# A change to a kernel

A Trainium2 kernel in raw Bass. Each change is traced through the code before it is run; then its result is given, and at the end why.

## The inputs

From the reference program:

~~~python
kernel_name = 'mk_adj_resnorm_d1_adj_r2_9131c3'
_drawn_inputs = setup_inputs
def setup_inputs(seed: int=0):
    np.random.seed(seed)
    _w = jnp.asarray
    def _rec_inputs():
        import jax
        import jax.numpy as jnp
        _gk = jax.random.key(seed)
        x = -0.0005963 + 1.001 * jax.random.normal(jax.random.fold_in(_gk, 1), (2048, 256), jnp.float32)
        _a = jax.random.bernoulli(jax.random.fold_in(_gk, 2), 0.00390625, (2048, 2048))
        _af = _a.astype(jnp.float32)
        adj = _af
        return (x, adj)
    x, adj = _rec_inputs()
    def _L0_gnn_setup():
        import jax, jax.numpy as jnp
        import numpy as np
        N = 3072
        D_IN = 256
        D_OUT = 256
        DENSITY = 0.005
        key = jax.random.key(seed)
        ks = jax.random.split(key, 12)
        x = jax.random.normal(ks[0], (N, D_IN), dtype=jnp.float32)
        adj_a = (jax.random.uniform(ks[1], (N, N)) < DENSITY).astype(jnp.float32)
        adj_b = (jax.random.uniform(ks[2], (N, N)) < DENSITY).astype(jnp.float32)
        W_sa = jax.random.normal(ks[3], (D_IN, D_OUT), dtype=jnp.float32) * (1.414 / np.sqrt(D_IN + D_OUT))
        a_sa = jax.random.normal(ks[4], (1, 2 * D_OUT), dtype=jnp.float32) * (1.414 / np.sqrt(1 + 2 * D_OUT))
        stdv = 1.0 / np.sqrt(D_OUT)
        W_gcnb = jax.random.uniform(ks[5], (D_IN, D_OUT), minval=-stdv, maxval=stdv, dtype=jnp.float32)
        b_gcnb = jax.random.uniform(ks[6], (D_OUT,), minval=-stdv, maxval=stdv, dtype=jnp.float32)
        s = 1.0 / np.sqrt(2 * D_IN)
        Wa = jax.random.uniform(ks[7], (1, 2 * D_IN), minval=-s, maxval=s, dtype=jnp.float32)
        ba = jax.random.uniform(ks[8], (1,), minval=-s, maxval=s, dtype=jnp.float32)
        Wb = jax.random.uniform(ks[9], (1, 2 * D_IN), minval=-s, maxval=s, dtype=jnp.float32)
        bb = jax.random.uniform(ks[10], (1,), minval=-s, maxval=s, dtype=jnp.float32)
        return {'x': x, 'adj_a': adj_a, 'adj_b': adj_b, 'W_sa': W_sa, 'a_sa': a_sa, 'W_gcnb': W_gcnb, 'b_gcnb': b_gcnb, 'Wa': Wa, 'ba': ba, 'Wb': Wb, 'bb': bb}
    _L0_gnn_all = _L0_gnn_setup()
    _L0_gnn_in = {k: v for k, v in _L0_gnn_all.items() if k in ('W_sa', 'a_sa', 'W_gcnb', 'b_gcnb', 'Wa', 'ba', 'Wb', 'bb')}
    del _L0_gnn_all
    return {'x': x, 'adj': adj, 'L0_gnn_W_sa': _L0_gnn_in['W_sa'], 'L0_gnn_a_sa': _L0_gnn_in['a_sa'], 'L0_gnn_W_gcnb': _L0_gnn_in['W_gcnb'], 'L0_gnn_b_gcnb': _L0_gnn_in['b_gcnb'], 'L0_gnn_Wa': _L0_gnn_in['Wa'], 'L0_gnn_ba': _L0_gnn_in['ba'], 'L0_gnn_Wb': _L0_gnn_in['Wb'], 'L0_gnn_bb': _L0_gnn_in['bb']}
def setup_inputs(seed=0):
    import zlib
    import numpy as np
    out = dict(_drawn_inputs(seed))
    spreads = {}
    factors = {'L0_gnn_a_sa': 2.762, 'L0_gnn_b_gcnb': 8.0, 'L0_gnn_Wa': 2.769}
    for name, (base, spread) in spreads.items():
        noise = np.random.default_rng([zlib.crc32(name.encode()), seed]).standard_normal(out[name].shape)
        drawn = base * np.exp(spread * noise) if base else spread * noise
        out[name] = jnp.asarray(drawn.astype(out[name].dtype))
    for name, factor in factors.items():
        out[name] = (out[name] * factor).astype(out[name].dtype)
    return out
~~~

## The kernel

This version passes the check below. Parts that the changes do not touch are left out, as marked.

~~~python
from contextlib import ExitStack
import concourse.bass as bass
from concourse import mybir
P = 128
F32 = mybir.dt.float32
BF16 = mybir.dt.bfloat16
FP16 = mybir.dt.float16
I32 = mybir.dt.int32
ALU = mybir.AluOpType
ACT = mybir.ActivationFunctionType
AX_X = mybir.AxisListType.X
SLOPE = 0.01
DEN_EPS = 1e-5
LN_EPS = 1e-5
EXP_ROOM = 80.0
ROW_SIZE = 8192.0
EXPONENT = 0x7F800000
CHUNK_BLOCKS = 2
GROUP = 4
def build(nc, x, adj, w_sa, a_sa, w_gcnb, b_gcnb, wa, ba, wb, bb, out):
    n, d = x.shape
    T = n // P
    KH = d // P
    CI = CHUNK_BLOCKS * P
    CHUNKS = n // CI
    GROUPS = T // GROUP
    RC = d + 4
    MC = d + 2
    FROM_G, FROM_H = 0, 1
    S_LEFT, S_RIGHT = d + 2, d + 3
    LOOP_PAIRS = (CHUNKS - 2) // 2
    MATS = 3
# ... lines 33 to 35 left out
    with ExitStack() as ctx:
        def sb(name, shape, dt):
            return ctx.enter_context(nc.sbuf_tensor(name, shape, dt))
        def sem(name):
            return ctx.enter_context(nc.semaphore(name))
        x_sb = sb("x_sb", [P, T, d], F32)
        adj_raw = sb("adj_raw", [P, 2, CHUNK_BLOCKS, n], F32)
# ... lines 43 to 49 left out
        xT = sb("xT", [P, 2, d], F32)
# ... lines 51 to 86 left out
        y_out = sb("y_out", [P, 2, d], F32)
        a_bc = y[:, :, :].rearrange("p b d -> p (b d)")
        a_prod = mix[:, 0, :]
        tp_bank = [ctx.enter_context(nc.psum_tensor(f"tp_bank{i}", [P, 512], F32)) for i in range(2)]
        sums = ctx.enter_context(nc.psum_tensor("sums", [P, 2 * MATS, 512], F32))
        acc = [sums[:, i, :] for i in range(2 * MATS)]
        proj_bank = [acc[1], acc[2]]
        adj0_bank, s_bank = acc[4], acc[5]
        w_loaded = sem("w_loaded")
        w_sa_loaded = sem("w_sa_loaded")
        a_loaded = sem("a_loaded")
        small_loaded = sem("small_loaded")
        x_loaded = [sem(f"x_loaded{g}") for g in range(GROUPS)]
        adj_loaded = [sem(f"adj_loaded{i}") for i in range(2)]
        consts_zeroed = sem("consts_zeroed")
# ... lines 102 to 108 left out
        xT_ready = sem("xT_ready")
# ... lines 110 to 120 left out
        s_row_ready = sem("s_row_ready")
        adjT_in_psum = sem("adjT_in_psum")
        a_ready = sem("a_ready")
        ac_ready = sem("ac_ready")
        b_ready = sem("b_ready")
        c_ready = sem("c_ready")
        a_sums_ready = sem("a_sums_ready")
        sums_ready = sem("sums_ready")
        sums_read = sem("sums_read")
# ... lines 130 to 143 left out
        rstd_ready = sem("rstd_ready")
        out_ready = sem("out_ready")
        out_stored = [sem(f"out_stored{b}") for b in range(2)]
        def adj_bf16(par, b, t):
            words = adj_raw[:, par, b, :].bitcast(BF16).rearrange("p (m two) -> p m two", two=2)
            return words[:, t * P:(t + 1) * P, 1]
        def is_first(c):
            return isinstance(c, int) and c == 0
        def tp_slot(bank, u):
            return bank[:, :].bitcast(BF16)[:, u * CI:(u + 1) * CI]
        block = ctx.enter_context(nc.Block())
        @block.sync
        def _(sp):
            def load_adj(c, par):
                for b in range(CHUNK_BLOCKS):
                    sp.dma_start(adj_raw[:, par, b, :], adj_v[bass.ds(c * CHUNK_BLOCKS + b, 1), :, :]
                                 .rearrange("q p m -> p (q m)")).then_inc(adj_loaded[par], 16)
            def store_chunk(c):
                for b in range(CHUNK_BLOCKS):
                    sp.wait_ge(out_ready, c * CHUNK_BLOCKS + b + 1)
                    sp.dma_start(out_v[bass.ds(c * CHUNK_BLOCKS + b, 1), :, :].rearrange("q p d -> p (q d)"),
                                 y_out[:, b, :]).then_inc(out_stored[b], 16)
            def step(c, par, load):
                if load:
                    sp.wait_ge(adjT_in_psum, (c + 2) * GROUPS)
                    load_adj(c + 3, 1 - par)
                store_chunk(c)
            def load_x(t0, t1, done):
                sp.dma_start(x_sb[:, t0:t1, :], x_v[:, t0:t1, :]).then_inc(done, 16)
            load_x(0, 1, row0_loaded)
            sp.dma_start(w_all[:, FROM_G, :, 0:d], w_gcnb.rearrange("(k p) n -> p k n", p=P)).then_inc(w_loaded, 16)
            sp.dma_start(w_all[:, FROM_H, :, 0:d], w_sa.rearrange("(k p) n -> p k n", p=P)).then_inc(w_sa_loaded, 16)
            sp.dma_start(a_bc, a_sa[0, :].partition_broadcast(P)).then_inc(a_loaded, 16)
            load_x(1, GROUP, x_loaded[0])
            for g in range(1, GROUPS):
                load_x(g * GROUP, (g + 1) * GROUP, x_loaded[g])
            load_adj(0, 0)
            load_adj(1, 1)
            sp.wait_ge(adjT_in_psum, GROUPS)
            load_adj(2, 0)
            with sp.Fori(0, (CHUNKS - 4) // 2) as k:
                for par in range(2):
                    step(2 * k + par, par, True)
            for c in range(CHUNKS - 4, CHUNKS):
                step(c, c % 2, c + 3 < CHUNKS)
            for b in range(CHUNK_BLOCKS):
                sp.wait_ge(out_stored[b], 16 * CHUNKS)
        @block.tensor
        def _(pe):
            pe.wait_ge(consts_ready, 2)
            def transpose_x(t):
                if t == 0:
                    pe.wait_ge(row0_loaded, 16)
                elif t % GROUP == 0 or t == 1:
                    pe.wait_ge(x_loaded[t // GROUP], 16)
                if t >= 2:
                    pe.wait_ge(xT_ready, t - 1)
                for k in range(KH):
                    mm = nc.tensor.transpose(tp_bank[t % 2][:, k * P:(k + 1) * P],
                                             x_sb[:, t, k * P:(k + 1) * P], ident_f[:, :])
                mm.then_inc(xT_in_psum, 1)
            def project(t):
                pe.wait_ge(xT_ready, t + 1)
                for part in (FROM_G, FROM_H):
                    if t:
                        pe.wait_ge(proj_ready, 2 * t - 1 + part)
                    for k in range(KH):
                        mm = nc.tensor.matmul(proj_bank[part][:, 0:RC], xT[:, t % 2, k * P:(k + 1) * P],
                                              w_all[:, part, k, :], start=(k == 0), stop=(k == KH - 1))
                    mm.then_inc(proj_in_psum, 1)
            def spread_s_left(t):
                if t % GROUP == 0 and t:
                    pe.wait_ge(s_row_ready, t // GROUP)
                for k in range(KH):
                    mm = nc.tensor.matmul(s_bank[:, (t % GROUP) * P:(t % GROUP + 1) * P], w_left[:, k, :],
                                          xT[:, t % 2, k * P:(k + 1) * P], start=(k == 0), stop=(k == KH - 1))
                mm.then_inc(s_row_in_psum, 1)
            def transpose_group(c, par, rnd, g, bank):
                if g == 0:
                    pe.wait_ge(adj_loaded[par], 16 * CHUNK_BLOCKS * rnd)
                for u in range(GROUP):
                    for b in range(CHUNK_BLOCKS):
                        mm = nc.tensor.transpose(tp_slot(bank, u)[:, b * P:(b + 1) * P],
                                                 adj_bf16(par, b, g * GROUP + u), ident_b[:, :])
                mm.then_inc(adjT_in_psum, 1)
            def products_a(g):
                pe.wait_ge(a_ready, g + 1)
                for t in range(g * GROUP, (g + 1) * GROUP):
                    pe.wait_ge(high_ready[0], t + 1)
                    pe.wait_ge(low_ready[0], t + 1)
                    for b in range(CHUNK_BLOCKS):
                        for half in range(2):
                            mm = nc.tensor.matmul(acc[b * MATS][:, 0:MC], left[:, 0, 0, t, b * P:(b + 1) * P],
                                                  right[:, 0, t, half, :], start=(t == 0 and half == 0),
                                                  stop=(t == T - 1 and half == 1))
                if g == GROUPS - 1:
                    mm.then_inc(a_sums_ready, CHUNK_BLOCKS)
            transpose_x(0)
            pe.wait_ge(w_loaded, 16 * 3)
            pe.wait_ge(pad_ready, 1)
            for t in range(T):
                if t + 1 < T:
                    transpose_x(t + 1)
                if t == 0:
                    pe.wait_ge(w_vecs_ready, 2 * KH)
                project(t)
                if t == 0:
                    pe.wait_ge(w_left_ready, KH)
                spread_s_left(t)
                if t % GROUP == 0 and t:
                    g = t // GROUP - 1
                    if g:
                        products_a(g - 1)
                        pe.wait_ge(ac_ready, g)
                    transpose_group(0, 0, 1, g, adj0_bank)
            pe.wait_ge(ac_ready, GROUPS - 1)
            transpose_group(0, 0, 1, GROUPS - 1, adj0_bank)
            products_a(GROUPS - 2)
            products_a(GROUPS - 1)
            def product(c, par, b, m, first):
                for t in range(T):
                    g = t // GROUP
                    if b == 0 and t % GROUP == 0:
                        pe.wait_ge((a_ready, b_ready, c_ready)[m], c * GROUPS + g + 1)
                    if first:
                        pe.wait_ge(high_ready[m], t + 1)
                        pe.wait_ge(low_ready[m], t + 1)
                    for half in range(2):
                        mm = nc.tensor.matmul(acc[b * MATS + m][:, 0:MC],
                                              left[:, par, m, t, b * P:(b + 1) * P],
                                              right[:, m, t, half, :],
                                              start=(t == 0 and half == 0), stop=(t == T - 1 and half == 1))
                if m == 0:
                    mm.then_inc(a_sums_ready, 1)
                if m == MATS - 1:
                    mm.then_inc(sums_ready, 1)
            def next_group(k, par, g):
                pe.wait_ge(ac_ready, (2 * k + par + 1) * GROUPS + g - 1)
                transpose_group(2 * k + par + 1, 1 - par, k + par + 1, g, tp_bank[g % 2])
            def step(k, par, nxt):
                c = 2 * k + par
                for b in range(CHUNK_BLOCKS):
                    for m in range(MATS):
                        if nxt and b * MATS + m < GROUPS:
                            next_group(k, par, b * MATS + m)
                        if m == 0:
                            pe.wait_ge(sums_read, c * CHUNK_BLOCKS + b - 1)
                        product(c, par, b, m, False)
            pe.wait_ge(proj_ready, 2 * T)
            pe.wait_ge(s_row_ready, GROUPS)
            next_group(0, 0, 0)
            next_group(0, 0, 1)
            for m in (1, 2):
                for b in range(CHUNK_BLOCKS):
                    product(0, 0, b, m, b == 0)
                    if m == 1:
                        next_group(0, 0, 2 + b)
            for m in range(MATS):
                for b in range(CHUNK_BLOCKS):
                    if m == 0:
                        pe.wait_ge(sums_read, b + 1)
                    product(1, 1, b, m, False)
                    if m * CHUNK_BLOCKS + b < GROUPS:
                        next_group(0, 1, m * CHUNK_BLOCKS + b)
            with pe.Fori(1, LOOP_PAIRS) as k:
                for par in range(2):
                    step(k, par, True)
            step(LOOP_PAIRS, 0, True)
            step(LOOP_PAIRS, 1, False)
        @block.scalar
        def _(act):
            for col, row in ((d, wa), (d + 1, wb)):
                act.dma_start(w_all[:, :, :, col:col + 1],
                              row.rearrange("a (s k p) -> p s k a", p=P, k=KH),
                              allow_slow_non_contiguous=True).then_inc(w_loaded, 16)
            act.dma_start(b_bc[:, :], b_gcnb.partition_broadcast(P)).then_inc(small_loaded, 16)
            act.dma_start(gate_b[:, 0:1], ba.partition_broadcast(P)).then_inc(small_loaded, 16)
            act.dma_start(gate_b[:, 1:2], bb.partition_broadcast(P)).then_inc(small_loaded, 16)
            def copy_xT(t):
                act.wait_ge(xT_in_psum, t + 1)
                if t >= 2:
                    act.wait_ge(s_row_in_psum, t - 1)
                nc.scalar.activation(xT[:, t % 2, :], tp_bank[t % 2][:, 0:d], ACT.Copy).then_inc(xT_ready, 1)
            def copy_proj(t):
                for part in (FROM_G, FROM_H):
                    act.wait_ge(proj_in_psum, 2 * t + part + 1)
                    nc.scalar.activation(proj[:, t, part, :], proj_bank[part][:, 0:RC],
                                         ACT.Copy).then_inc(proj_ready, 1)
            def exps(g):
                ts = slice(g * GROUP, (g + 1) * GROUP)
                act.wait_ge(clip_ready, g + 1)
                nc.scalar.activation(p_raw[:, ts], s_clip[:, ts, 1], ACT.Exp, scale=-1.0)
                nc.scalar.activation(p_top[:, ts], s_clip[:, ts, 1], ACT.Exp, scale=-1.0)
                nc.scalar.activation(q_raw[:, ts], proj[:, ts, FROM_H, S_RIGHT], ACT.Exp,
                                     scale=-SLOPE).then_inc(exps_ready, 1)
            def high_a(t):
                act.wait_ge(scale_a_ready, 1)
                nc.scalar.activation(right[:, 0, t, 0, :], proj[:, t, FROM_G, 0:MC], ACT.Copy,
                                     scale=scale[:, 0, t:t + 1]).then_inc(high_ready[0], 1)
            def copy_a(par, t, bank):
                return nc.scalar.activation(left[:, par, 0, t, :], tp_slot(bank, t % GROUP), ACT.Copy,
                                            scale=row_pow[:, t:t + 1])
            def copy_ac(par, t, bank):
                return nc.scalar.activation(left[:, par, 2, t, :], tp_slot(bank, t % GROUP), ACT.Copy,
                                            scale=left_c[:, t:t + 1])
            def copy_a_first(t):
                g = t // GROUP
                act.wait_ge(scale_a_ready, 2)
                act.wait_ge(scale_bc_ready, g + 1)
                act.wait_ge(adjT_in_psum, g + 1)
                a, ac = copy_a(0, t, adj0_bank), copy_ac(0, t, adj0_bank)
                if t % GROUP == GROUP - 1:
                    a.then_inc(a_ready, 1)
                    ac.then_inc(ac_ready, 1)
            def copy_s_row(g):
                act.wait_ge(s_row_in_psum, (g + 1) * GROUP)
                nc.scalar.activation(s_left_row[:, g * 512:(g + 1) * 512], s_bank, ACT.Copy).then_inc(s_row_ready, 1)
            def after(g, u):
                if u == 0:
                    exps(g)
                high_a(g * GROUP + u)
                if u > 0:
                    copy_a_first(g * GROUP + u - 1)
                if u == GROUP - 1:
                    copy_a_first(g * GROUP + u)
            copy_xT(0)
            for t in range(T):
                if t + 1 < T:
                    copy_xT(t + 1)
                copy_proj(t)
                if t % GROUP == GROUP - 1:
                    copy_s_row(t // GROUP)
                if t >= GROUP:
                    after(t // GROUP - 1, t % GROUP)
            for u in range(GROUP):
                after(GROUPS - 1, u)
            nc.scalar.activation(u_raw[:, 0, :], s_clip[:, :, 0], ACT.Exp, scale=-1.0)
            nc.scalar.activation(u_raw[:, 1, :], proj[:, :, FROM_H, S_LEFT], ACT.Exp, scale=-SLOPE).then_inc(u_ready, 1)
            def copy_group(c, par, g, recycled):
                if g == 0 and recycled:
                    act.wait_ge(sums_ready, (c - 1) * CHUNK_BLOCKS)
                act.wait_ge(adjT_in_psum, c * GROUPS + g + 1)
                for u in range(GROUP):
                    a = copy_a(par, g * GROUP + u, tp_bank[g % 2])
                a.then_inc(a_ready, 1)
                for u in range(GROUP):
                    ac = copy_ac(par, g * GROUP + u, tp_bank[g % 2])
                ac.then_inc(ac_ready, 1)
            def gate_ab(c, b):
                q = c * CHUNK_BLOCKS + b
                act.wait_ge(z_ready, q + 1)
                nc.scalar.activation(attn[:, b, :], z[:, b, :], ACT.Sigmoid).then_inc(attn_ready, 1)
                act.wait_ge(attn_ready, q + 1)
                nc.scalar.activation(xb[:, b, :], xb[:, b, :], ACT.Copy,
                                     scale=attn[:, b, 1:2]).then_inc(xb_gated_ready, 1)
            def squash(c, b):
                q = c * CHUNK_BLOCKS + b
                act.wait_ge(sums_read, q + 1)
                nc.scalar.activation(mix[:, b, :], mix[:, b, :], ACT.Sigmoid).then_inc(sig_ready, 1)
            def step(c, par, nxt, recycled=True):
                if nxt:
                    copy_group(c + 1, 1 - par, 0, recycled)
                gate_ab(c, 0)
                if nxt:
                    for g in range(1, GROUPS):
                        copy_group(c + 1, 1 - par, g, recycled)
                squash(c, 0)
                gate_ab(c, 1)
                squash(c, 1)
            for g in range(GROUPS):
                copy_group(1, 1, g, False)
            for b in range(CHUNK_BLOCKS):
                gate_ab(0, b)
            for b in range(CHUNK_BLOCKS):
                squash(0, b)
            for g in range(GROUPS):
                copy_group(2, 0, g, True)
            for b in range(CHUNK_BLOCKS):
                gate_ab(1, b)
            for b in range(CHUNK_BLOCKS):
                squash(1, b)
            with act.Fori(1, LOOP_PAIRS) as k:
                for par in range(2):
                    step(2 * k + par, par, True)
            step(CHUNKS - 2, 0, True)
            step(CHUNKS - 1, 1, False)
        @block.vector
        def _(dve):
# ... lines 432 to 450 left out
            nc.vector.tensor_reduce(w_max[:, 0:1], w_all[:, :, :, 0:d + 2].rearrange("p s k c -> p (s k) c"),
                                    mybir.AxisListType.XY, ALU.max, apply_absolute_value=True).then_inc(w_max_part, 1)
            steps = [0]
            def settled(op):
                steps[0] += 1
                op.then_inc(cols, 1)
                dve.wait_ge(cols, steps[0])
            dve.wait_ge(row0_loaded, 16)
            for g in range(GROUPS):
                dve.wait_ge(x_loaded[g], 16)
                op = nc.vector.tensor_reduce(x_max[:, g * GROUP:(g + 1) * GROUP],
                                             x_sb[:, g * GROUP:(g + 1) * GROUP, :], AX_X, ALU.max,
                                             apply_absolute_value=True)
            dve.wait_ge(w_max_ready, 1)
            settled(op)
            settled(nc.vector.tensor_scalar(row_bound[:, :], x_max[:, :], w_max[:, 1:2], float(d), ALU.mult, ALU.mult))
            settled(nc.vector.tensor_scalar(row_top[:, :], row_bound[:, :], 1.0, None, ALU.max))
            settled(nc.vector.tensor_scalar(row_inv[:, :].bitcast(I32), row_top[:, :].bitcast(I32),
                                            EXPONENT, EXPONENT, ALU.bitwise_and, ALU.bitwise_xor))
            nc.vector.tensor_scalar(scale[:, 0, :], row_inv[:, :], ROW_SIZE / 2, None,
                                    ALU.mult).then_inc(scale_a_ready, 1)
            nc.vector.tensor_scalar(row_pow[:, :].bitcast(I32), row_top[:, :].bitcast(I32), EXPONENT, None,
                                    ALU.bitwise_and).then_inc(scale_a_ready, 1)
            def columns(g):
                t0, t1 = g * GROUP, (g + 1) * GROUP
                dve.wait_ge(proj_ready, 2 * t1)
                nc.vector.tensor_scalar(s_clip[:, t0:t1, :], proj[:, t0:t1, FROM_H, S_LEFT:S_RIGHT + 1],
                                        -EXP_ROOM, EXP_ROOM, ALU.max, ALU.min).then_inc(clip_ready, 1)
                nc.vector.tensor_scalar(s_neg[:, t0:t1], proj[:, t0:t1, FROM_H, S_RIGHT], -1.0, None, ALU.mult)
                dve.wait_ge(scale_a_ready, 2)
                dve.wait_ge(exps_ready, g + 1)
                settled(nc.vector.reciprocal(p_rec[:, t0:t1], p_top[:, t0:t1]))
                settled(nc.vector.tensor_tensor(p_rest[:, t0:t1], p_raw[:, t0:t1], p_rec[:, t0:t1], ALU.mult))
                nc.vector.tensor_tensor(left_c[:, t0:t1], row_pow[:, t0:t1], p_top[:, t0:t1], ALU.mult)
                nc.vector.tensor_tensor(scale[:, 1, t0:t1], q_raw[:, t0:t1], scale[:, 0, t0:t1], ALU.mult)
                nc.vector.tensor_tensor(scale[:, 2, t0:t1], p_rest[:, t0:t1], scale[:, 0, t0:t1],
                                        ALU.mult).then_inc(scale_bc_ready, 1)
                dve.wait_ge(scale_bc_ready, g + 1)
                settled(nc.vector.tensor_copy(right[:, 1:3, t0:t1, 0, d], scale[:, 1:3, t0:t1]))
                nc.vector.tensor_tensor(right[:, 1:3, t0:t1, 1, d], scale[:, 1:3, t0:t1],
                                        right[:, 1:3, t0:t1, 0, d], ALU.subtract)
            def low(m, t):
                part, width = (FROM_G, MC) if m == 0 else (FROM_H, d)
                dve.wait_ge(high_ready[m], t + 1)
                nc.vector.scalar_tensor_tensor(out=right[:, m, t, 1, 0:width], in0=proj[:, t, part, 0:width],
                                               scalar=scale[:, m, t:t + 1], in1=right[:, m, t, 0, 0:width],
                                               op0=ALU.mult, op1=ALU.subtract).then_inc(low_ready[m], 1)
            def gate(m, c, par, g, recycled=True):
                if g == 0 and recycled:
                    dve.wait_ge(sums_ready, (c - 1) * CHUNK_BLOCKS)
                dve.wait_ge(a_ready if m == 1 else ac_ready, c * GROUPS + g + 1)
                s_row = s_left_row[:, bass.ds(c * CI, CI)]
                for u in range(GROUP):
                    t = g * GROUP + u
                    op = nc.vector.scalar_tensor_tensor(out=left[:, par, m, t, :], in0=s_row,
                                                        scalar=s_neg[:, t:t + 1],
                                                        in1=left[:, par, 0 if m == 1 else 2, t, :],
                                                        op0=ALU.is_lt if m == 1 else ALU.is_ge, op1=ALU.mult)
                op.then_inc(b_ready if m == 1 else c_ready, 1)
            def from_a(c, b):
                q = c * CHUNK_BLOCKS + b
                acc_a = acc[b * MATS]
                dve.wait_ge(a_sums_ready, q + 1)
                gate_q = gate_x[:, bass.ds(q, 1), :].rearrange("p q s -> p (q s)")
                nc.vector.scalar_tensor_tensor(out=z[:, b, :], in0=acc_a[:, d:d + 2], scalar=1.0 / ROW_SIZE,
                                               in1=gate_q, op0=ALU.mult, op1=ALU.add)
                nc.vector.scalar_tensor_tensor(out=xb[:, b, :], in0=acc_a[:, 0:d], scalar=1.0 / ROW_SIZE,
                                               in1=b_bc[:, :], op0=ALU.mult, op1=ALU.add).then_inc(z_ready, 1)
            def from_bc(c, b):
                q = c * CHUNK_BLOCKS + b
                acc_b, acc_c = acc[b * MATS + 1], acc[b * MATS + 2]
                dve.wait_ge(sums_ready, q + 1)
                uv_q = uv[:, bass.ds(q, 1), :].rearrange("p q s -> p (q s)")
                nc.vector.tensor_tensor(den_b[:, b, :], acc_b[:, d:d + 1], uv_q[:, 1:2],
                                        ALU.mult).then_inc(den_b_ready, 1)
                dve.wait_ge(den_b_ready, q + 1)
                nc.vector.scalar_tensor_tensor(out=den[:, b, :], in0=acc_c[:, d:d + 1], scalar=uv_q[:, 0:1],
                                               in1=den_b[:, b, :], op0=ALU.mult, op1=ALU.add).then_inc(den_ready, 1)
                dve.wait_ge(den_ready, 2 * q + 1)
                nc.vector.tensor_scalar(den[:, b, :], den[:, b, :], DEN_EPS, None, ALU.add).then_inc(den_ready, 1)
                dve.wait_ge(den_ready, 2 * q + 2)
                nc.vector.reciprocal(rden[:, b, :], den[:, b, :]).then_inc(rden_ready, 1)
                dve.wait_ge(rden_ready, q + 1)
                dve.wait_ge(attn_ready, q + 1)
                nc.vector.tensor_scalar(alpha[:, b, :], uv_q, rden[:, b, :], attn[:, b, 0:1], ALU.mult,
                                        ALU.mult).then_inc(alpha_ready, 1)
                dve.wait_ge(alpha_ready, q + 1)
                dve.wait_ge(xb_gated_ready, q + 1)
                nc.vector.scalar_tensor_tensor(out=mix[:, b, :], in0=acc_b[:, 0:d], scalar=alpha[:, b, 1:2],
                                               in1=xb[:, b, :], op0=ALU.mult,
                                               op1=ALU.add).then_inc(mix_b_ready, 1)
                dve.wait_ge(mix_b_ready, q + 1)
                nc.vector.scalar_tensor_tensor(out=mix[:, b, :], in0=acc_c[:, 0:d], scalar=alpha[:, b, 0:1],
                                               in1=mix[:, b, :], op0=ALU.mult, op1=ALU.add).then_inc(sums_read, 1)
            def statistics(c, b):
                q = c * CHUNK_BLOCKS + b
                dve.wait_ge(y_ready, q + 1)
                nc.vector.bn_stats(stats[:, b, :], y[:, b, :]).then_inc(stats_ready, 1)
                if b > 0 or not is_first(c):
                    normalise(c, 0) if b else normalise(c - 1, 1)
                else:
                    dve.wait_ge(stats_ready, q + 1)
                nc.vector.bn_aggr(mean_var[:, b, :], stats[:, b, :]).then_inc(mean_var_ready, 1)
                dve.wait_ge(mean_var_ready, q + 1)
                nc.vector.tensor_scalar(var_eps[:, b, :], mean_var[:, b, 1:2], LN_EPS, None,
                                        ALU.add).then_inc(var_eps_ready, 1)
            def normalise(c, b, more=True):
                q = c * CHUNK_BLOCKS + b
                if more:
                    dve.wait_ge(stats_ready, q + 2)
                dve.wait_ge(rstd_ready, q + 1)
                if not is_first(c):
                    dve.wait_ge(out_stored[b], 16 * c)
                nc.vector.tensor_scalar(y_out[:, b, :], y[:, b, :], mean_var[:, b, 0:1], rstd[:, b, :],
                                        ALU.subtract, ALU.mult).then_inc(out_ready, 1)
            def step(c, par, nxt):
                def gates(g):
                    if nxt:
                        gate(1, c + 1, 1 - par, g)
                        gate(2, c + 1, 1 - par, g)
                gates(0)
                statistics(c - 1, 1)
                from_a(c, 0)
                gates(1)
                gates(2)
                from_bc(c, 0)
                gates(3)
                statistics(c, 0)
                from_a(c, 1)
                from_bc(c, 1)
            def lows(m, g):
                for t in range(g * GROUP, (g + 1) * GROUP):
                    low(m, t)
            nc.vector.memset(right[:, 1:3, :, :, d + 1:d + 2], 0.0)
            columns(0)
            columns(1)
            for m in range(MATS):
                lows(m, 0)
            dve.wait_ge(s_row_ready, 1)
            gate(1, 0, 0, 0, recycled=False)
            gate(2, 0, 0, 0, recycled=False)
            columns(2)
            for m in range(MATS):
                lows(m, 1)
            gate(1, 0, 0, 1)
            gate(2, 0, 0, 1)
            columns(3)
            lows(0, 2)
            lows(0, 3)
            for m in (1, 2):
                for g in (2, 3):
                    lows(m, g)
                    gate(m, 0, 0, g)
            dve.wait_ge(u_ready, 1)
            dve.wait_ge(small_loaded, 16 * 3)
            nc.vector.tensor_scalar(uv[:, :, :], u_raw[:, :, :].rearrange("p s t -> p t s"), 1.0 / ROW_SIZE, None,
                                    ALU.mult).then_inc(cols, 1)
            for s in range(2):
                nc.vector.tensor_scalar(gate_x[:, :, s:s + 1], proj[:, :, FROM_H, d + s:d + s + 1],
                                        gate_b[:, s:s + 1], None, ALU.add).then_inc(cols, 1)
            dve.wait_ge(cols, steps[0] + 3)
            dve.wait_ge(s_row_ready, GROUPS)
            from_a(0, 0)
            from_a(0, 1)
            for g in range(GROUPS):
                gate(1, 1, 1, g, recycled=False)
            from_bc(0, 0)
            gate(2, 1, 1, 0)
            statistics(0, 0)
            from_bc(0, 1)
            for g in range(1, GROUPS):
                gate(2, 1, 1, g)
            statistics(0, 1)
            gate(1, 2, 0, 0)
            gate(2, 2, 0, 0)
            from_a(1, 0)
            from_a(1, 1)
            for g in range(1, GROUPS):
                gate(1, 2, 0, g)
                gate(2, 2, 0, g)
            from_bc(1, 0)
            statistics(1, 0)
            from_bc(1, 1)
            with dve.Fori(1, LOOP_PAIRS) as k:
                for par in range(2):
                    step(2 * k + par, par, True)
            step(CHUNKS - 2, 0, True)
            step(CHUNKS - 1, 1, False)
            statistics(CHUNKS - 1, 1)
            normalise(CHUNKS - 1, 1, more=False)
        @block.gpsimd
        def _(pool):
# ... lines 643 to 649 left out
            def high(m, t):
                nc.gpsimd.tensor_tensor(right[:, m, t, 0, 0:d], proj[:, t, FROM_H, 0:d],
                                        scale[:, m, t:t + 1].to_broadcast([P, d]), ALU.mult).then_inc(high_ready[m], 1)
# ... lines 653 to 655 left out
            for g in range(GROUPS):
                pool.wait_ge(scale_bc_ready, g + 1)
                for m in (1, 2):
                    for t in range(g * GROUP, (g + 1) * GROUP):
                        high(m, t)
            def finish(c, b, recycled):
                q = c * CHUNK_BLOCKS + b
                pool.wait_ge(sig_ready, q + 1)
                if recycled:
                    pool.wait_ge(out_ready, q - 1)
                nc.gpsimd.tensor_tensor(y[:, b, :], x_sb[:, bass.ds(q, 1), :].rearrange("p q d -> p (q d)"),
                                        mix[:, b, :], ALU.add).then_inc(y_ready, 1)
                pool.wait_ge(var_eps_ready, q + 1)
                nc.gpsimd.tensor_tensor(rstd[:, b, :], var_eps[:, b, :], minus_half[:, :],
                                        ALU.pow).then_inc(rstd_ready, 1)
# ... lines 671 to 675 left out
_INS = ["x", "adj", "L0_gnn_W_sa", "L0_gnn_a_sa", "L0_gnn_W_gcnb", "L0_gnn_b_gcnb",
        "L0_gnn_Wa", "L0_gnn_ba", "L0_gnn_Wb", "L0_gnn_bb"]
def kernel(**inputs):
# ... lines 679 to 684 left out
    for name in _INS:
        a = _np.ascontiguousarray(inputs[name])
        arrays[f"in_{name}_dram"] = a
        args.append(nc.dram_tensor(f"in_{name}_dram", a.shape, _mybir.dt.from_np(a.dtype), kind="ExternalInput").ap())
    o = nc.dram_tensor("out_dram", tuple(inputs["x"].shape), _mybir.dt.float32, kind="ExternalOutput").ap()
# ... lines 690 to 693 left out
~~~

## The check

Each version is built for the chip and then run in the instruction-level simulator with its race detector on. The run must end, and the outputs must be finite and agree with the reference within bounds. A version can fail by a data race, a semaphore race, a deadlock, NaN or inf, wrong values, a read of memory that it has not written, or a refusal by the build. The simulator fills memory that was never written with NaN and refuses most reads of bytes that still belong to an earlier tile.

## Change 1, to the kernel above

~~~diff
--- before.py
+++ after.py
@@ -90,8 +90,10 @@
         tp_bank = [ctx.enter_context(nc.psum_tensor(f"tp_bank{i}", [P, 512], F32)) for i in range(2)]
         sums = ctx.enter_context(nc.psum_tensor("sums", [P, 2 * MATS, 512], F32))
         acc = [sums[:, i, :] for i in range(2 * MATS)]
+        x_bank = tp_bank[0]
         proj_bank = [acc[1], acc[2]]
-        adj0_bank, s_bank = acc[4], acc[5]
+        first_bank = [acc[4], tp_bank[1]]
+        s_bank = acc[5]
         w_loaded = sem("w_loaded")
         w_sa_loaded = sem("w_sa_loaded")
         a_loaded = sem("a_loaded")
@@ -147,6 +149,11 @@
         def adj_bf16(par, b, t):
             words = adj_raw[:, par, b, :].bitcast(BF16).rearrange("p (m two) -> p m two", two=2)
             return words[:, t * P:(t + 1) * P, 1]
+        def group_count(c, g):
+            return 2 * g + c + 1 if isinstance(c, int) and c < 2 else c * GROUPS + g + 1
+        def gate_count(c, g):
+            turns = [(0, 0), (1, 0), (0, 1), (1, 1), (0, 2), (0, 3), (1, 2), (1, 3)]
+            return turns.index((c, g)) + 1 if isinstance(c, int) and c < 2 else c * GROUPS + g + 1
         def is_first(c):
             return isinstance(c, int) and c == 0
         def tp_slot(bank, u):
@@ -179,7 +186,7 @@
                 load_x(g * GROUP, (g + 1) * GROUP, x_loaded[g])
             load_adj(0, 0)
             load_adj(1, 1)
-            sp.wait_ge(adjT_in_psum, GROUPS)
+            sp.wait_ge(adjT_in_psum, group_count(0, GROUPS - 1))
             load_adj(2, 0)
             with sp.Fori(0, (CHUNKS - 4) // 2) as k:
                 for par in range(2):
@@ -196,10 +203,10 @@
                     pe.wait_ge(row0_loaded, 16)
                 elif t % GROUP == 0 or t == 1:
                     pe.wait_ge(x_loaded[t // GROUP], 16)
-                if t >= 2:
-                    pe.wait_ge(xT_ready, t - 1)
+                if t:
+                    pe.wait_ge(xT_ready, t)
                 for k in range(KH):
-                    mm = nc.tensor.transpose(tp_bank[t % 2][:, k * P:(k + 1) * P],
+                    mm = nc.tensor.transpose(x_bank[:, k * P:(k + 1) * P],
                                              x_sb[:, t, k * P:(k + 1) * P], ident_f[:, :])
                 mm.then_inc(xT_in_psum, 1)
             def project(t):
@@ -227,7 +234,7 @@
                                                  adj_bf16(par, b, g * GROUP + u), ident_b[:, :])
                 mm.then_inc(adjT_in_psum, 1)
             def products_a(g):
-                pe.wait_ge(a_ready, g + 1)
+                pe.wait_ge(a_ready, group_count(0, g))
                 for t in range(g * GROUP, (g + 1) * GROUP):
                     pe.wait_ge(high_ready[0], t + 1)
                     pe.wait_ge(low_ready[0], t + 1)
@@ -238,6 +245,10 @@
                                                   stop=(t == T - 1 and half == 1))
                 if g == GROUPS - 1:
                     mm.then_inc(a_sums_ready, CHUNK_BLOCKS)
+            def first_group(c, g):
+                if g:
+                    pe.wait_ge(ac_ready, group_count(c, g - 1))
+                transpose_group(c, c, 1, g, first_bank[c])
             transpose_x(0)
             pe.wait_ge(w_loaded, 16 * 3)
             pe.wait_ge(pad_ready, 1)
@@ -250,21 +261,20 @@
                 if t == 0:
                     pe.wait_ge(w_left_ready, KH)
                 spread_s_left(t)
-                if t % GROUP == 0 and t:
-                    g = t // GROUP - 1
-                    if g:
-                        products_a(g - 1)
-                        pe.wait_ge(ac_ready, g)
-                    transpose_group(0, 0, 1, g, adj0_bank)
-            pe.wait_ge(ac_ready, GROUPS - 1)
-            transpose_group(0, 0, 1, GROUPS - 1, adj0_bank)
+                g = t // GROUP - 1
+                if g >= 0 and t % GROUP in (0, 2):
+                    first_group(t % GROUP // 2, g)
+                if g >= 1 and t % GROUP == 2:
+                    products_a(g - 1)
+            for c in range(2):
+                first_group(c, GROUPS - 1)
             products_a(GROUPS - 2)
             products_a(GROUPS - 1)
             def product(c, par, b, m, first):
                 for t in range(T):
                     g = t // GROUP
                     if b == 0 and t % GROUP == 0:
-                        pe.wait_ge((a_ready, b_ready, c_ready)[m], c * GROUPS + g + 1)
+                        pe.wait_ge((a_ready, b_ready, c_ready)[m], (gate_count if m else group_count)(c, g))
                     if first:
                         pe.wait_ge(high_ready[m], t + 1)
                         pe.wait_ge(low_ready[m], t + 1)
@@ -291,20 +301,10 @@
                         product(c, par, b, m, False)
             pe.wait_ge(proj_ready, 2 * T)
             pe.wait_ge(s_row_ready, GROUPS)
-            next_group(0, 0, 0)
-            next_group(0, 0, 1)
             for m in (1, 2):
                 for b in range(CHUNK_BLOCKS):
                     product(0, 0, b, m, b == 0)
-                    if m == 1:
-                        next_group(0, 0, 2 + b)
-            for m in range(MATS):
-                for b in range(CHUNK_BLOCKS):
-                    if m == 0:
-                        pe.wait_ge(sums_read, b + 1)
-                    product(1, 1, b, m, False)
-                    if m * CHUNK_BLOCKS + b < GROUPS:
-                        next_group(0, 1, m * CHUNK_BLOCKS + b)
+            step(0, 1, True)
             with pe.Fori(1, LOOP_PAIRS) as k:
                 for par in range(2):
                     step(k, par, True)
@@ -323,7 +323,7 @@
                 act.wait_ge(xT_in_psum, t + 1)
                 if t >= 2:
                     act.wait_ge(s_row_in_psum, t - 1)
-                nc.scalar.activation(xT[:, t % 2, :], tp_bank[t % 2][:, 0:d], ACT.Copy).then_inc(xT_ready, 1)
+                nc.scalar.activation(xT[:, t % 2, :], x_bank[:, 0:d], ACT.Copy).then_inc(xT_ready, 1)
             def copy_proj(t):
                 for part in (FROM_G, FROM_H):
                     act.wait_ge(proj_in_psum, 2 * t + part + 1)
@@ -346,12 +346,12 @@
             def copy_ac(par, t, bank):
                 return nc.scalar.activation(left[:, par, 2, t, :], tp_slot(bank, t % GROUP), ACT.Copy,
                                             scale=left_c[:, t:t + 1])
-            def copy_a_first(t):
+            def copy_first(c, t):
                 g = t // GROUP
                 act.wait_ge(scale_a_ready, 2)
                 act.wait_ge(scale_bc_ready, g + 1)
-                act.wait_ge(adjT_in_psum, g + 1)
-                a, ac = copy_a(0, t, adj0_bank), copy_ac(0, t, adj0_bank)
+                act.wait_ge(adjT_in_psum, group_count(c, g))
+                a, ac = copy_a(c, t, first_bank[c]), copy_ac(c, t, first_bank[c])
                 if t % GROUP == GROUP - 1:
                     a.then_inc(a_ready, 1)
                     ac.then_inc(ac_ready, 1)
@@ -359,13 +359,14 @@
                 act.wait_ge(s_row_in_psum, (g + 1) * GROUP)
                 nc.scalar.activation(s_left_row[:, g * 512:(g + 1) * 512], s_bank, ACT.Copy).then_inc(s_row_ready, 1)
             def after(g, u):
+                t0 = g * GROUP
                 if u == 0:
                     exps(g)
-                high_a(g * GROUP + u)
-                if u > 0:
-                    copy_a_first(g * GROUP + u - 1)
-                if u == GROUP - 1:
-                    copy_a_first(g * GROUP + u)
+                high_a(t0 + u)
+                first = {0: [(1, t0 - 2), (1, t0 - 1)] if g else [], 1: [(0, t0), (0, t0 + 1)],
+                         2: [(0, t0 + 2), (0, t0 + 3)], 3: [(1, t0), (1, t0 + 1)]}
+                for c, t in first[u]:
+                    copy_first(c, t)
             copy_xT(0)
             for t in range(T):
                 if t + 1 < T:
@@ -377,10 +378,12 @@
                     after(t // GROUP - 1, t % GROUP)
             for u in range(GROUP):
                 after(GROUPS - 1, u)
+            for t in (T - 2, T - 1):
+                copy_first(1, t)
             nc.scalar.activation(u_raw[:, 0, :], s_clip[:, :, 0], ACT.Exp, scale=-1.0)
             nc.scalar.activation(u_raw[:, 1, :], proj[:, :, FROM_H, S_LEFT], ACT.Exp, scale=-SLOPE).then_inc(u_ready, 1)
-            def copy_group(c, par, g, recycled):
-                if g == 0 and recycled:
+            def copy_group(c, par, g):
+                if g == 0:
                     act.wait_ge(sums_ready, (c - 1) * CHUNK_BLOCKS)
                 act.wait_ge(adjT_in_psum, c * GROUPS + g + 1)
                 for u in range(GROUP):
@@ -400,28 +403,21 @@
                 q = c * CHUNK_BLOCKS + b
                 act.wait_ge(sums_read, q + 1)
                 nc.scalar.activation(mix[:, b, :], mix[:, b, :], ACT.Sigmoid).then_inc(sig_ready, 1)
-            def step(c, par, nxt, recycled=True):
+            def step(c, par, nxt):
                 if nxt:
-                    copy_group(c + 1, 1 - par, 0, recycled)
+                    copy_group(c + 1, 1 - par, 0)
                 gate_ab(c, 0)
                 if nxt:
                     for g in range(1, GROUPS):
-                        copy_group(c + 1, 1 - par, g, recycled)
+                        copy_group(c + 1, 1 - par, g)
                 squash(c, 0)
                 gate_ab(c, 1)
                 squash(c, 1)
-            for g in range(GROUPS):
-                copy_group(1, 1, g, False)
             for b in range(CHUNK_BLOCKS):
                 gate_ab(0, b)
             for b in range(CHUNK_BLOCKS):
                 squash(0, b)
-            for g in range(GROUPS):
-                copy_group(2, 0, g, True)
-            for b in range(CHUNK_BLOCKS):
-                gate_ab(1, b)
-            for b in range(CHUNK_BLOCKS):
-                squash(1, b)
+            step(1, 1, True)
             with act.Fori(1, LOOP_PAIRS) as k:
                 for par in range(2):
                     step(2 * k + par, par, True)
@@ -471,12 +467,14 @@
                                     ALU.mult).then_inc(scale_a_ready, 1)
             nc.vector.tensor_scalar(row_pow[:, :].bitcast(I32), row_top[:, :].bitcast(I32), EXPONENT, None,
                                     ALU.bitwise_and).then_inc(scale_a_ready, 1)
-            def columns(g):
+            def scores(g):
                 t0, t1 = g * GROUP, (g + 1) * GROUP
                 dve.wait_ge(proj_ready, 2 * t1)
                 nc.vector.tensor_scalar(s_clip[:, t0:t1, :], proj[:, t0:t1, FROM_H, S_LEFT:S_RIGHT + 1],
                                         -EXP_ROOM, EXP_ROOM, ALU.max, ALU.min).then_inc(clip_ready, 1)
                 nc.vector.tensor_scalar(s_neg[:, t0:t1], proj[:, t0:t1, FROM_H, S_RIGHT], -1.0, None, ALU.mult)
+            def scales(g):
+                t0, t1 = g * GROUP, (g + 1) * GROUP
                 dve.wait_ge(scale_a_ready, 2)
                 dve.wait_ge(exps_ready, g + 1)
                 settled(nc.vector.reciprocal(p_rec[:, t0:t1], p_top[:, t0:t1]))
@@ -495,10 +493,10 @@
                 nc.vector.scalar_tensor_tensor(out=right[:, m, t, 1, 0:width], in0=proj[:, t, part, 0:width],
                                                scalar=scale[:, m, t:t + 1], in1=right[:, m, t, 0, 0:width],
                                                op0=ALU.mult, op1=ALU.subtract).then_inc(low_ready[m], 1)
-            def gate(m, c, par, g, recycled=True):
-                if g == 0 and recycled:
+            def gate(m, c, par, g):
+                if not (isinstance(c, int) and c < 2) and g == 0:
                     dve.wait_ge(sums_ready, (c - 1) * CHUNK_BLOCKS)
-                dve.wait_ge(a_ready if m == 1 else ac_ready, c * GROUPS + g + 1)
+                dve.wait_ge(a_ready if m == 1 else ac_ready, group_count(c, g))
                 s_row = s_left_row[:, bass.ds(c * CI, CI)]
                 for u in range(GROUP):
                     t = g * GROUP + u
@@ -582,23 +580,25 @@
                 for t in range(g * GROUP, (g + 1) * GROUP):
                     low(m, t)
             nc.vector.memset(right[:, 1:3, :, :, d + 1:d + 2], 0.0)
-            columns(0)
-            columns(1)
-            for m in range(MATS):
-                lows(m, 0)
-            dve.wait_ge(s_row_ready, 1)
-            gate(1, 0, 0, 0, recycled=False)
-            gate(2, 0, 0, 0, recycled=False)
-            columns(2)
-            for m in range(MATS):
-                lows(m, 1)
-            gate(1, 0, 0, 1)
-            gate(2, 0, 0, 1)
-            columns(3)
-            lows(0, 2)
-            lows(0, 3)
+            scores(0)
+            scales(0)
+            for g in range(1, GROUPS - 1):
+                scores(g)
+                lows(0, g - 1)
+                scales(g)
+                lows(1, g - 1)
+                lows(2, g - 1)
+                if g == 1:
+                    dve.wait_ge(s_row_ready, 1)
+                for c in range(2):
+                    gate(1, c, c, g - 1)
+                    gate(2, c, c, g - 1)
+            scores(GROUPS - 1)
+            lows(0, GROUPS - 2)
+            scales(GROUPS - 1)
+            lows(0, GROUPS - 1)
             for m in (1, 2):
-                for g in (2, 3):
+                for g in (GROUPS - 2, GROUPS - 1):
                     lows(m, g)
                     gate(m, 0, 0, g)
             dve.wait_ge(u_ready, 1)
@@ -612,25 +612,13 @@
             dve.wait_ge(s_row_ready, GROUPS)
             from_a(0, 0)
             from_a(0, 1)
-            for g in range(GROUPS):
-                gate(1, 1, 1, g, recycled=False)
+            for m in (1, 2):
+                for g in (GROUPS - 2, GROUPS - 1):
+                    gate(m, 1, 1, g)
             from_bc(0, 0)
-            gate(2, 1, 1, 0)
             statistics(0, 0)
             from_bc(0, 1)
-            for g in range(1, GROUPS):
-                gate(2, 1, 1, g)
-            statistics(0, 1)
-            gate(1, 2, 0, 0)
-            gate(2, 2, 0, 0)
-            from_a(1, 0)
-            from_a(1, 1)
-            for g in range(1, GROUPS):
-                gate(1, 2, 0, g)
-                gate(2, 2, 0, g)
-            from_bc(1, 0)
-            statistics(1, 0)
-            from_bc(1, 1)
+            step(1, 1, True)
             with dve.Fori(1, LOOP_PAIRS) as k:
                 for par in range(2):
                     step(2 * k + par, par, True)
~~~

### Trace

1. The diff, in order.
 - `x_bank = tp_bank[0]`, `first_bank = [acc[4], tp_bank[1]]`, `s_bank = acc[5]`: PSUM roles.
 - `group_count`, `gate_count`: new wait values.
 - SP: first wait on `adjT_in_psum`.
 - PE: single-bank x transposes with wait `xT_ready >= t`; `products_a` wait; `first_group`; new loop schedule; new values in `product`; chunk 1 now through `step(0, 1, True)`.
 - ACT: `copy_xT` reads `x_bank`; `copy_first(c, t)`; new `after`; `copy_group` loses `recycled`; `step(1, 1, True)` replaces hand-written code.
 - DVE: `columns` split into `scores`/`scales`; `gate` waits; prologue reordered; `step(1, 1, True)`.

 Sizes: T=16, GROUPS=4, CHUNKS=8, LOOP_PAIRS=3.

2. `group_count` against PE order. `first_group` runs at t=4 (0,0), 6 (1,0), 8 (0,1), 10 (1,1), 12 (0,2), 14 (1,2), then (0,3), (1,3). `adjT_in_psum` thus reads 1..8, and 2g+c+1 gives the same numbers. SP waits for 7, when chunk 0 is fully transposed, then loads chunk 2 into parity 0. `step(0, ...)` waits for 8, then loads chunk 3 into parity 1. The values agree.

3. `group_count` against ACT order of `a_ready`/`ac_ready`. (0,0) ends in `after(0,2)`; (1,0) in `after(1,0)`; (0,1) in `after(1,2)`; (1,1) in `after(2,0)`; (0,2) in `after(2,2)`; (1,2) in `after(3,0)`; (0,3) in `after(3,2)`; (1,3) in the tail pair T-2, T-1. Counts 1..8 in that order match.

4. `gate_count` against DVE order. The loop g=1,2 issues (0,0),(1,0),(0,1),(1,1) for each m; then (0,2),(0,3) per m; after `from_a`, (1,2),(1,3) per m. `turns` lists exactly this, for `b_ready` and `c_ready` separately. At c=2 the formula gives 9, following 8.

5. Single x bank. `transpose_x(t)` waits `xT_ready >= t`, the copy of t-1, so no write meets the read. At t=0 PE transposes x(1) after `copy_xT(0)`. `copy_xT(t+1)` waits `s_row_in_psum >= t`, met by `spread_s_left(t-1)`, which PE finished earlier. No cycle; xT's two slots stay protected.

6. Does the prologue deadlock? ACT at t=4 needs `clip_ready` 1, from `scores(0)` with `proj_ready` 8, set at ACT t=3. ACT at t=5 needs `scale_bc_ready` 1, from `scales(0)` after `exps_ready` 1. `scores(1)` needs proj 16 (ACT t=7); `lows(0,0)` needs `high_ready[0]` 4 (t=7); `scales(1)` needs exps 2 (t=8). Gates of c=1, g=0 need ac 2, ACT t=8, whose source is PE t=6. PE t=10 needs ac 2 as well, then `products_a(0)` needs `low_ready[0]` 4, available. Round two: `scores(2)` needs proj 24 (t=11), `lows(0,1)` high 8 (t=11), `scales(2)` exps 3 (t=12), gates (1,1) count 4 (ACT t=12, PE t=10). PE t=14 needs ac 4 and `low_ready[0]` 8, both earlier. Every dependency points back.

7. The end of the prologue. `first_group(0,3)` needs ac 5 (ACT t=14). `first_group(1,3)` needs ac 6, `after(3,0)`, which needs clip 4 from `scores(3)` with proj 32 (t=15). `scales(3)` follows `lows(0,2)` with high 12. `after(3,3)` copies (1,12) and needs adjT 8, which PE issues before `products_a(2)`. `products_a(3)` needs high 16 and low 16, supplied by `after(3,3)` and `lows(0,3)`. It finishes.

8. The removed `next_group(0,0,1)` held a wait `ac_ready >= 4`, which proved that chunk 0 had left `acc[4]`. `product(0,0,1,1)` now writes `acc[4]`. The gate that sets `b_ready` 6 itself waits only for `a_ready` 7, while `copy_ac(0,15)` comes after that increment and reads the same bank. Is that a race or bank collision? `products_a(GROUPS - 1)` waits `high_ready[0] >= 16`, set by `high_a(15)` in `after(3,3)`, which ACT issues after `copy_first(0, 15)` in `after(3,2)`. The Trainium skill says ScalarE's queue is strict FIFO and that attached increments fire on completion; the kernel's own `exps` likewise publishes three activations through the last one. So the read has ended before PE passes. The other banks: `acc[5]` by `s_row_ready` 4, `acc[1]`/`acc[2]` by `proj_ready` 32.

9. `tp_bank` handover. `next_group(0,1,0)` uses `tp_bank[0]`, last read by `copy_xT(15)`, which `project(15)` awaited. It needs `adj_loaded[0]` 16*2*2=64, chunk 2's load. `next_group(0,1,1)` uses `tp_bank[1]` and waits ac 8, all of chunk 1 copied. g=2 waits 9, chunk 2's group 0 copied. All agree.

10. Sums in `step(0,1)`. b=0 waits `sums_read` 1 before `acc[0..2]`, b=1 waits 2 before `acc[3..5]`. `a_sums_ready` goes 2, 3, 4 and `sums_ready` 1..4; `from_a(1,0)` wants 3, `from_bc(1,0)` wants 3. Chunk 1's m=0 product waits a_ready up to 8, closed by ACT's tail.

11. ACT and DVE `step(1,1)`. `copy_group(2,0,0)` waits `sums_ready` 2, so left parity 0 is free, and adjT 9. DVE `gates(0)` wants 9; `statistics(0,1)` wants y 2, from `squash(0,1)` issued before ACT's step. `gate_ab(1,0)` wants z 3, from `from_a(1,0)`, after PE's `product(1,1,0,0)`. `next_group` 3 wants ac 10, from `copy_group(2,0,1)` after that gate. `gates(3)` wants 12; PE issues that transpose before waiting `sums_read` 2. No cycle. The statistics/normalise order is unchanged: (0,0),(0,1),(1,0), then the loop. The Pool's call lines (671 to 675) are left out, but its order of y and rstd sees the same sequence.

12. Data for early chunk 1 gates: chunk 1 reads `s_left_row[256:512]`; `copy_s_row(0)` writes 0:512 and `s_row_ready` 1 is awaited. `s_neg` of group g-1 precedes the settled ops of `scales(g-1)`; for group 3, `scales(3)` also stands before its gates. `lows(0, g-1)` reads `scale[:,0]`, awaited in `scales(0)`. `right[..., 1, d]` for a group is written before that group's lows of m=1,2, so `low_ready` covers it for PE.

13. In the loops c is a register from 2 up, so both helpers use the old formula; the last steps have c=6,7. Arithmetic is the same per element.

14. Weighing: no fault was found. The riskiest new access is the matmul into `acc[4]` after the removed `ac_ready` wait, closed by `pe.wait_ge(high_ready[0], t + 1)` at t=15 with ACT's issue order. The forecast is a pass.

Verdict before the run: it passes the check (chance of passing: 90 in 100).

### Result

The version passed the check.

## Why change 1 passed

A near version failed with a data race:

~~~text
RaceCondition: Single-core race (core 0)
READ(adj_raw) without proper synchronization with prior op WRITE(adj_raw) that updates adj_loaded0 to 48, but this READ only waited on adj_loaded0 >= 32. The prior op is SDMA packets on HWDGE queue of SP (qSPDynamicHW) engines 0,1,2,3,4,5,6,7,8,9,10,11,12,13,14,15 (#12 on engine 0).
Prior Instruction I-65 :  SP DMACopy wait:S[adjT_in_psum]>=4 out=[dt.float32@adj_raw_set:[[8192, 128], [1, 2048]]] in=[dt.float32@in_adj_dram_set+1048576:[[2048, 128], [1, 2048]]] queue=qSPDynamicHW mode=Copy oob_is_err=True cce_op=AluOpType.bypass single_packet=False ant_dge_precooked=True  update:S[adj_loaded0]+=16
[cut]
~~~

From that version to this one:

~~~diff
--- before.py
+++ after.py
@@ -187,5 +187,5 @@
             load_adj(0, 0)
             load_adj(1, 1)
-            sp.wait_ge(adjT_in_psum, GROUPS)
+            sp.wait_ge(adjT_in_psum, group_count(0, GROUPS - 1))
             load_adj(2, 0)
             with sp.Fori(0, (CHUNKS - 4) // 2) as k:
~~~

The easiest place to break is the reuse of `adj_raw` parity 0. Chunks 0 and 1 now alternate on the tensor queue, so `adjT_in_psum` counts (0,0), (1,0), (0,1), (1,1), (0,2), (1,2), (0,3), (1,3) as 1 to 8. Before change 1, only chunk 0 was counted in 1 to 4, so `GROUPS` = 4 meant that all of it had been transposed. Here 4 means only its groups 0 and 1. `group_count(0, GROUPS - 1)` is 7, the increment on the last transpose of (0,3), so `load_adj(2, 0)` starts after the last read of chunk 0.

The near version kept `sp.wait_ge(adjT_in_psum, GROUPS)`. Its message shows that wait on the DMA, whose source offset 1048576 is row 512, the first block of chunk 2. The DMA takes `adj_loaded0` from 32 to 48. The read had waited only for 32, which is chunk 0's count. It is likely a transpose of chunk 0's group 2 or 3, since the message prints no reader.

The deciding rule, that an overwrite must wait until the last reader is done, here by waiting for its count, comes from the code's counts and the message. The skill's DMA page adds that any semaphore wait is made on the issuing sequencer before dispatch, so this line is where the load is held. A chip run of either version: not run.

The trace in hindsight. The forecast was right. Step 2 decided it: it listed the new transpose order, gave SP the value 7 and placed the load of chunk 2 after the last group of chunk 0. The pass agrees with step 8, where `high_ready[0]` at 16 replaces the removed `ac_ready` wait before `acc[4]` is written, and with the deadlock walk of steps 6 and 7. Step 11 left the Pool's call lines as unseen, and the pass shows no hang or race from them in the simulator. Step 14 named `acc[4]` as the riskiest access, while the near version broke at the buffer reload closed in step 2.

To carry over. When a change interleaves two streams that increment one semaphore, recount every wait on it, including waits on other engines: a number that once meant "all of chunk 0" can come to mean half of it, and a buffer reload behind it then overwrites unread data.
